# A change to a kernel

A Trainium2 kernel in raw Bass. Each change is traced through the code before it is run; then its result is given, and at the end why.

## The inputs

From the reference program:

~~~python
kernel_name = 'mk_gps_d1_gnn_r32_a1e355'
~~~

The reference program's inputs, by name, type and shape:

~~~text
x: float32 [3125, 256]
src: int32 [50000]
dst: int32 [50000]
edge_weight: float32 [50000]
L0_gnn_W: float32 [512, 256]
L0_gnn_b: float32 [256]
L0_mix_w_qkv: float32 [768, 256, 5]
L0_mix_bn_gamma: float32 [768]
L0_mix_bn_beta: float32 [768]
L0_mix_w_dw: float32 [768, 1, 5]
L0_mix_w_pw: float32 [768, 32, 1]
L0_mix_w_res: float32 [256, 512, 1]
L0_mix_b_res: float32 [256]
L0_ffn_Wr: float32 [256, 8]
L0_ffn_br: float32 [8]
L0_ffn_ln_g: float32 [8, 256]
L0_ffn_ln_b: float32 [8, 256]
L0_ffn_W1: float32 [8, 256, 1024]
L0_ffn_b1: float32 [8, 1024]
L0_ffn_W2: float32 [8, 1024, 256]
L0_ffn_b2: float32 [8, 256]
~~~

## The kernel

This version passes the check below. Parts that the changes do not touch are left out, as marked.

~~~python
from contextlib import ExitStack
import numpy as np
import concourse.bass as bass
from concourse import mybir
ALU = mybir.AluOpType
ACT = mybir.ActivationFunctionType
AX = mybir.AxisListType.X
F32 = mybir.dt.float32
BF16 = mybir.dt.bfloat16
F16 = mybir.dt.float16
I32 = mybir.dt.int32
ds = bass.ds
N, C, E = 3125, 256, 50000
T = 125
NT = N // T
EC = E // T
KC = 20
NK = EC // KC
GE = 8
GCOL = 3
NQ = GCOL * GE
NF = 6
EG = 128 // GE
KG = (KC * T + NT * (GE - 1)) // GE
assert NK * KC == EC and KG <= GCOL * 128
EB = (NK * KG + NT * (EG - 1)) // EG
BQ = 112
ZA = 15
assert EB <= 4 * BQ
SPARE = 4 * BQ * EG
MID = float(KG * GE // 2)
Q3 = 768
OC = Q3 // 128
NG = 16
TC = 500
NE, H = 8, 1024
TB = (2 * N + NE * 127) // 128
ZW = C + NE
LC = 5
ROUND = 12582912.0
CEIL = 127.0 / 128 - 0.5 + 1.0 / 256
# ... lines 42 to 48 stand in the diff
GT = 32
SEG = NT + 3
def up(n):
    return (n - 1.0) / n - 0.5 + 0.5 / n
def down(n):
    return -0.5 + 0.5 / n
LN_EPS = 1e-5
MAXNORM = float(np.float32(1.0 - 1e-5))
REACH = float(np.arctanh(np.float64(MAXNORM)))
# ... lines 58 to 60 left out
def need(eng, sem, count):
    if isinstance(count, int) and count <= 0:
        return
    eng.wait_ge(sem, count)
def over(eng, count, ring, body, ahead=0, peel=1):
    last = (count - ahead) // ring
# ... lines 67 to 76 left out
def build(nc, io):
    with ExitStack() as ctx:
        def sb(name, shape, dt=F32):
            return ctx.enter_context(nc.sbuf_tensor(name, shape, dt))
        def sem(name):
            return ctx.enter_context(nc.semaphore(name))
        A = sb("arena_a", [128, OC * N])
        CC = sb("arena_c", [128, NT * C + 2 * N + GR * C])
        D = sb("arena_d", [128, 4 * H])
        ED = sb("arena_e", [128, 4 * H])
        X = sb("x", [128, NT, C])
# ... lines 88 to 93 left out
        def cutter(area):
            at = [0]
            def cut(n, dt=F32):
                a = area[:, at[0]:at[0] + n]
                at[0] += n
                return a if dt == F32 else a.bitcast(dt)
            return cut
        HC = A[:, :].rearrange("p (j n) -> p j n", j=OC)
        W1 = A[:, 0:NE * 2 * H].rearrange("p (e k h) -> p e k h", e=NE, k=2)
        b2s = A[0:3, NE * 2 * H:NE * 2 * H + NE * C // 2].bitcast(BF16).rearrange("p (e c) -> p e c", e=NE)
        ACC = CC[0:T, 2 * N:2 * N + NT * C].rearrange("p (t c) -> p t c", t=NT)
        S = CC[:, 0:2 * N]
        HT = S.rearrange("p (k n) -> p k n", k=2)
# ... lines 107 to 109 left out
        cut = cutter(small)
        iota, ident, tri, ones = [cut(128) for _ in range(4)]
        pcol = cut(1)
        jcol = cut(4)
        bg = cut(C)
# ... lines 115 to 121 left out
        b1c = [cut(8) for _ in range(2)]
        ones3 = cut(64, BF16)
        (rstd, s1, nrm, sq_h, sq_s, cc_, epsc, zbias, o2, f2, tmpa, tmpb, tmpc, rz, wgt1, wgt2, scl, hbias, rs1,
# ... lines 125 to 142 stand in the diff
        ybuf = [cut(C)[0:T, :] for _ in range(2)] + [R[0:T, 2700 + C * s:2700 + C * s + C] for s in range(YB - 2)]
        cut = cutter(ED)
# ... lines 145 to 151 stand in the diff
        cut = cutter(ED)
        recs_raw = cut(4 * 128 * NF // 2, BF16)[0:BQ, :].rearrange("p (q e f) -> p q e f", q=4, f=NF)
        wcols = cut(4 * BQ)
        gix = cut(4 * BQ, I32)
        rowb = cut(2 * BQ, BF16)
        cut = cutter(ED)
        hot = [cut(T * 4, BF16).rearrange("p (n c) -> p n c", c=8) for _ in range(2)]
        cut = cutter(ED[:, 2656:])
# ... lines 160 to 166 stand in the diff
        etile = cut(4)[0:BQ, :]
        epack = cut(1)[0:BQ, :]
        etile_i = cut(1, I32)[0:BQ, :]
        assert 4 * 64 + EC // 2 + 2 * EC + NK * GCOL * NT + 4 * NT + 6 <= GR * C
        cut = cutter(R[:, GR * C - 256:])
        ident_b, tri_b, ones_b = [cut(64, BF16) for _ in range(3)]
        ident_h = cut(64, F16)
        cut = cutter(R)
        pa, pb = [cut(EC)[0:T, :] for _ in range(2)]
        e_q = cut(EC // 2, BF16)[0:T, :]
# ... lines 177 to 186 stand in the diff
        wq = cut(2 * Q3).rearrange("p (k c) -> p k c", k=2)
        bd = cut(OC * 128).rearrange("p (j c) -> p j c", j=OC)
        wres = cut(4 * C).rearrange("p (k c) -> p k c", k=4)
        bres = cut(C)[0:T, :]
        iota_g = D[:, 4096 - T * 4:4096].bitcast(BF16).rearrange("p (n c) -> p n c", c=8)
        cut = cutter(D)
        oT = [cut(500).rearrange("p (k n) -> p k n", k=4) for _ in range(2)]
        osq = cut(512)[0:T, :]
        cut = cutter(bn)
        dw, gamma, beta, bna, bnb, bnt = [cut(OC) for _ in range(6)]
        bst = cut(42 * OC).rearrange("p (j i k) -> p j i k", j=OC, i=7)
        bmv = cut(2 * OC).rearrange("p (j k) -> p j k", j=OC)
        cut = cutter(S)
# ... lines 200 to 205 left out
        cut = cutter(D)
        bhi, bmid, blo = [cut(C // 2, BF16)[0:NE, :] for _ in range(3)]
        zT = [cut(2 * T).rearrange("p (k n) -> p k n", k=2) for _ in range(2)]
        cut = cutter(D)
        lists = [cut(2 * LC * 64, BF16)[0:T, :].rearrange("p (i n) -> p i n", i=2 * LC) for _ in range(2)]
        owner = [cut(3 * LC * TB, BF16)[0:T, :].rearrange("p (i f b) -> p i f b", i=2 * LC, f=3) for _ in range(2)]
        cut = cutter(D)
# ... lines 213 to 215 left out
        cut = cutter(A[:, NE * (2 * H + C // 2):])
        xeT = [cut(2 * 128).rearrange("p (k n) -> p k n", k=2) for _ in range(2)]
        ysb = [cut(C) for _ in range(2)]
        cut = cutter(ED)
# ... lines 220 to 229 left out
        cut = cutter(bn)
# ... lines 231 to 236 left out
        ps = ctx.enter_context(nc.psum_tensor("ps", [128, 8, 512], F32))
# ... lines 238 to 240 left out
        ld_src, ld_edges, ld_w, ld_bd = sem("ld_src"), sem("ld_edges"), sem("ld_w"), sem("ld_bd")
        ld_x = [sem(f"ld_x{u}") for u in range(5)]
        ld_g = sem("ld_g")
        zeroed, bd_zeroed = sem("zeroed"), sem("bd_zeroed")
        filled = sem("filled")
        pool_c = sem("pool_c")
        dve_step, pool_step = sem("dve_step"), sem("pool_step")
        row_in = sem("row_in")
        row_out = sem("row_out")
        act_go = sem("act_go")
# ... lines 251 to 259 stand in the diff
        e_scat, e_tr, e_rec = sem("edge_scattered"), sem("edge_transposed"), sem("edge_records")
        etile_ready, tile_row_in = sem("etile_ready"), sem("tile_row_in")
        ln_ready, hb_ready = sem("ln_ready"), sem("hb_ready")
        tp_done, tp_evac = sem("tp_done"), sem("tp_evac")
        y_mm, y_ready, acc_ready, acc_init = sem("y_mm"), sem("y_ready"), sem("acc_ready"), sem("acc_init")
        y_out = [sem(f"y_stored{k}") for k in range(YB)]
        qk_mm, qk_act, qk_dve = sem("qk_mm"), sem("qk_act"), sem("qk_dve")
        bn_ready, hc_ready, bd_ready = sem("bn_ready"), sem("hc_ready"), sem("bd_ready")
# ... lines 268 to 270 left out
        recs_in = sem("recs_in")
# ... lines 272 to 289 left out
        def _(sp):
# ... lines 291 to 294 left out
            for half in range(2):
                sp.dma_start(gnn2[:, :, C * half:C * half + C],
                             io["gnn_W"][C * half:C * half + C, :].rearrange("(k p) c -> p k c", k=2)).then_inc(ld_g, 16)
            sp.dma_start(bg[0:T, :], io["gnn_b"].partition_broadcast(T)).then_inc(ld_g, 16)
            sp.wait_ge(zeroed, 1)
            sp.dma_start(io["rec_d"][0:SPARE, :].rearrange("(p j) f -> p (j f)", p=BQ), zero[0:BQ, :].bitcast(BF16)).then_inc(filled, 16)
            sp.dma_start(Wr, io["Wr"].rearrange("(k p) e -> p k e", p=128)).then_inc(ld_w, 16)
            sp.dma_start(br[0:T, :], io["br"].partition_broadcast(T)).then_inc(ld_w, 16)
            sp.dma_start(b1T, io["b1T"]).then_inc(ld_w, 16)
            sp.dma_start(lng, io["ln_gT"].rearrange("(k p) e -> p k e", p=128)).then_inc(ld_w, 16)
            sp.dma_start(lnb, io["ln_bT"].rearrange("(k p) e -> p k e", p=128)).then_inc(ld_w, 16)
            y_t = io["y_d"].rearrange("(t p) c -> p t c", p=T)
# ... lines 307 to 328 stand in the diff
            sp.wait_ge(ft_ready, 1)
            for e in range(3):
# ... lines 331 to 337 left out
            for e in range(NE):
                sp.dma_start(W1[:, e, :, :], io["W1"][e].rearrange("(k p) h -> p k h", p=128)).then_inc(w1_in, 16)
# ... lines 340 to 358 left out
        def _(pool):
            P = nc.gpsimd
            count = [0]
            def chain(ins):
                count[0] += 1
                ins.then_inc(pool_step, 1)
                pool.wait_ge(pool_step, count[0])
# ... lines 366 to 368 left out
            P.iota(jcol, [[1, 4]], base=0, channel_multiplier=4, allow_small_or_imprecise_dtypes=True).then_inc(pool_c, 1)
            P.iota(lval, [[128, GCOL]], base=0, channel_multiplier=1, allow_small_or_imprecise_dtypes=True).then_inc(pool_c, 1)
            P.iota(spare.rearrange("p k g -> p (k g)"), [[128, NK * GCOL]], base=SPARE, channel_multiplier=1,
                   allow_small_or_imprecise_dtypes=True).then_inc(pool_c, 1)
            P.iota(iota_c, [[1, 128], [0, KC]], base=0, channel_multiplier=0, allow_small_or_imprecise_dtypes=True).then_inc(pool_c, 1)
            P.iota(iota_g, [[1, T], [0, 8]], base=0, channel_multiplier=0, allow_small_or_imprecise_dtypes=True).then_inc(pool_c, 1)
            pool.wait_ge(ld_edges, 32)
            pool.wait_ge(e_bits, 2)
            P.tensor_copy(field[:, 1, :], bits_a)
            P.tensor_copy(field[:, 0, :], bits_b)
            chain(P.tensor_copy(field[:, 3, :], w_e))
            chain(P.tensor_tensor(w_e, w_e, field[:, 3, :], ALU.subtract))
            chain(P.tensor_copy(field[:, 4, :], w_e))
            P.tensor_tensor(field[:, 5, :], w_e, field[:, 4, :], ALU.subtract).then_inc(e_field, 1)
            kt = "p (k t) -> p k t"
            gfirst_k = gfirst.rearrange(kt, k=NK)
            koff_k, delta_k = koff.rearrange(kt, k=NK), delta.rearrange(kt, k=NK)
# ... lines 386 to 428 stand in the diff
            for b in range(EB):
                need(pool, g_mm, b - GR + 1)
                pool.indirect_dma_start(ring[:, b % GR, :], None, io["y_d"],
                                        bass.IndirectOffsetOnAxis(gix[:, b:b + 1], 0)).then_inc(gth[b % GR], 16)
# ... lines 433 to 435 left out
            for t in range(ZA, NT):
                P.tensor_scalar(X[0:T, t, :], X[0:T, t, :], rz[:, t:t + 1], zbias[:, t:t + 1], ALU.mult, ALU.add).then_inc(z_put2, 1)
# ... lines 438 to 440 left out
            def fetch_tokens(b):
                need(pool, m_xt, b - 3)
                need(pool, m_wc, b - 3)
                pool.indirect_dma_start(xsb[b % 4], None, io["z_d"],
                                        bass.IndirectOffsetOnAxis(fetch[:, b:b + 1], 0)).then_inc(xs_in[b % 4], 16)
            for b in range(3):
                fetch_tokens(b)
            for b in range(TB):
# ... lines 449 to 452 left out
                pool.indirect_dma_start(io["out"], bass.IndirectOffsetOnAxis(home[:, b:b + 1], 0), ysb[b % 2], None,
                                        compute_op=ALU.add, oob_is_err=True).then_inc(added, 16)
# ... lines 455 to 467 stand in the diff
                need(pe, tp_evac, t - 1)
                for k in range(2):
                    mm = nc.tensor.transpose(ps[:, 4 - 2 * (t % 2), 128 * k:128 * k + T],
                                             hb[t % 2][:, 128 * k:128 * k + 128], ident[0:T, 0:T])
                mm.then_inc(tp_done, 1)
            def nodes(t):
                pe.wait_ge(tp_evac, t + 1)
                need(pe, y_ready, t - 2)
                need(pe, acc_ready, t - 2)
# ... lines 477 to 495 stand in the diff
                for c in range(KC):
# ... lines 497 to 504 stand in the diff
                for q in range(4):
                    mm = nc.tensor.transpose(psb[:, f, 128 * q:128 * q + BQ], recs_raw[:, q, :, f], ident_b[0:BQ, 0:BQ])
            mm.then_inc(e_tr, 1)
            pe.wait_ge(e_rec, 3)
            pe.wait_ge(y_ready, NT)
            pe.wait_ge(acc_ready, NT)
# ... lines 511 to 516 left out
            pe.wait_ge(ld_w, 16 * 11)
            def project(n):
# ... lines 519 to 521 left out
                for k in range(2):
                    mm = nc.tensor.matmul(ps[:, j, 0:w], wq[:, k, 128 * j:128 * j + 128], HT[:, k, i * TC:i * TC + w],
# ... lines 524 to 531 left out
            def channel_rows(t):
# ... lines 533 to 535 left out
                for j in range(OC):
                    mm = nc.tensor.transpose(psf[0:T, 128 * j:128 * j + 128], HC[:, j, T * t:T * t + T], ident)
                mm.then_inc(p_h, 1)
            def channel_sums(t):
                pe.wait_ge(bd_ready, 1)
                need(pe, a_s, t)
                for j in range(OC):
                    mm = nc.tensor.matmul(psf[0:T, 1024 + 128 * j:1152 + 128 * j], HC[:, j, T * t:T * t + T], bd[:, j, :],
                                          start=True, stop=True)
                mm.then_inc(p_s, 1)
            def mix_transpose(t):
                pe.wait_ge(v_at, 5 * (t + 1))
                need(pe, a_oT, t)
                for k in range(4):
                    mm = nc.tensor.transpose(ps[:, 4, 128 * k:128 * k + T], o[t % 2][:, 128 * k:128 * k + 128], ident[0:T, 0:T])
# ... lines 551 to 601 left out
            for g in range(NT // LC):
# ... lines 603 to 605 left out
                for i in range(2 * LC):
                    mm = nc.tensor.matmul(ps[:, 2, 0:2 * TB], lists[g % 2][:, i, :],
# ... lines 608 to 613 left out
            def ex_x(b, s, r):
                pe.wait_ge(xs_in[s], 16 * (r + 1))
                need(pe, m_xe, 2 * b)
                for k in range(2):
                    mm = nc.tensor.transpose(ps[:, 6, 128 * k:128 * k + 128], xsb[s][:, 128 * k:128 * k + 128], ident)
                mm.then_inc(m_xt, 1)
            def ex_1(b, s):
# ... lines 621 to 623 left out
                for j in range(8):
                    for k in range(2):
                        mm = nc.tensor.matmul(psf[:, 1024 * s + 128 * j:1024 * s + 128 * j + 128],
# ... lines 627 to 629 left out
            def ex_2(b, s, e):
# ... lines 631 to 634 left out
                for k in range(8):
                    mm = nc.tensor.matmul(out, gel[s][:, 128 * k:128 * k + 128], W2[:, ds(e, 1), k, :], start=False, stop=(k == 7))
                mm.then_inc(m_g2, 1)
# ... lines 638 to 650 left out
        @block.scalar
        def _(act):
# ... lines 653 to 660 stand in the diff
            nc.scalar.activation(tmpb, tmpa, ACT.Sqrt).then_inc(row_out, 1)
            act.wait_ge(row_in, 3)
# ... lines 663 to 665 left out
            def make_h(t):
                need(act, tp_done, t - 1)
                nc.scalar.activation(hb[t % 2], X[0:T, t, :], ACT.Identity, bias=hbias[:, t:t + 1],
                                     scale=scl[:, t:t + 1]).then_inc(hb_ready, 1)
            def turn_out(t):
                act.wait_ge(tp_done, t + 1)
                nc.scalar.activation(HT[:, :, T * t:T * t + T],
                                     ps[:, 4 - 2 * (t % 2), 0:256].rearrange("p (k n) -> p k n", k=2)[:, :, 0:T],
                                     ACT.Copy).then_inc(tp_evac, 1)
            def nodes_out(t):
                act.wait_ge(y_mm, t + 1)
# ... lines 677 to 686 stand in the diff
                    turn_out(t + 1)
# ... lines 688 to 698 stand in the diff
                if b >= EB:
                    return
                act.wait_ge(hot_ready, b // 8 + 1)
                need(act, g_mm, b - SR + 1)
                nc.scalar.activation(sel[b % SR], hot[b // 8 % 2][:, :, b % 8], ACT.Copy, scale=wcols[:, b:b + 1]).then_inc(selm, 1)
            def project_out(n):
                i, j = n // OC, n % OC
                w = min(TC, N - i * TC)
                act.wait_ge(qk_mm, n + 1)
                nc.scalar.activation(HC[:, j, i * TC:i * TC + w], ps[:, j, 0:w], ACT.Copy).then_inc(qk_act, 1)
# ... lines 709 to 816 left out
            def gelu(b, s, r):
# ... lines 818 to 820 left out
                for j in range(8):
                    ins = nc.scalar.activation(gel[s % 2][:, 128 * j:128 * j + 128],
# ... lines 823 to 835 left out
        def _(v):
            V = nc.vector
            count = [0]
            def chain(ins):
                count[0] += 1
                ins.then_inc(dve_step, 1)
                v.wait_ge(dve_step, count[0])
# ... lines 843 to 845 left out
            v.wait_ge(pool_c, 2)
            V.tensor_scalar(tri, iota, pcol, None, ALU.is_gt)
            V.tensor_scalar(tri_b, iota, pcol, None, ALU.is_gt)
            V.tensor_scalar(ident_b, iota, pcol, None, ALU.is_equal)
            V.tensor_scalar(ident_h, iota, pcol, None, ALU.is_equal)
            V.tensor_scalar(ident, iota, pcol, None, ALU.is_equal)
            v.wait_ge(ld_src, 16)
# ... lines 853 to 865 stand in the diff
            V.tensor_scalar(bits_b, dst_i, -128, None, ALU.bitwise_and).then_inc(e_bits, 1)
            for u in range(5):
# ... lines 868 to 871 left out
            def layer_aggr():
                chain(V.tensor_tensor(tmpa, stats[:, :, 2], stats[:, :, 5], ALU.add))
                V.tensor_tensor(mean_, stats[:, :, 1], stats[:, :, 4], ALU.add)
                chain(V.tensor_tensor(tmpb, stats[:, :, 1], stats[:, :, 4], ALU.subtract))
# ... lines 876 to 880 left out
            v.sem_inc(row_in, 1)
            tk = "p (t k) -> p t k"
# ... lines 883 to 888 left out
            V.scalar_tensor_tensor(tmpa, tmpa, float(C), rstd, ALU.mult, ALU.mult).then_inc(row_in, 1)
            v.wait_ge(e_pre, 1)
# ... lines 891 to 893 left out
            gcum_k, gfirst_k = gcum.rearrange(kt, k=NK), gfirst.rearrange(kt, k=NK)
# ... lines 895 to 901 left out
            chain(V.tensor_copy(koff.rearrange(kt, k=NK), ng_kt))
            V.tensor_tensor_scan(gcum2, ng, ng, 0.0, ALU.add, ALU.max)
            chain(V.tensor_tensor_scan(gcum, koff, koff, 0.0, ALU.add, ALU.max))
# ... lines 905 to 910 stand in the diff
            chain(V.tensor_scalar(sq_s, sq_s, 1.0, None, ALU.add))
            chain(V.reciprocal(nrm, nrm))
            v.wait_ge(row_out, 3)
            chain(V.scalar_tensor_tensor(s1, tmpc, 0.5, nrm, ALU.mult, ALU.mult))
            chain(V.tensor_tensor(sq_s, sq_s, s1, ALU.subtract))
            chain(V.tensor_scalar(tmpb, tmpb, 0.05, None, ALU.is_lt))
            chain(V.tensor_tensor(sq_s, sq_s, tmpb, ALU.mult))
            chain(V.tensor_tensor(s1, s1, sq_s, ALU.add))
# ... lines 919 to 973 stand in the diff
                need(v, e_mm, k - 1)
                V.tensor_tensor(hotp[h], e_p[:, cols].unsqueeze(1).to_broadcast([T, 128, KC]), iota_c, ALU.is_equal)
                chain(V.tensor_tensor(hotq[h], e_q[:, cols].unsqueeze(1).to_broadcast([T, NQ, KC]), iota_c[:, 0:NQ, :], ALU.is_equal))
                V.tensor_tensor(hotf[h].rearrange("p (f q) c -> p f q c", f=NF), hotq[h].unsqueeze(1).to_broadcast([T, NF, NQ, KC]),
# ... lines 978 to 995 stand in the diff
            chain(V.tensor_tensor(w4, w4, psb[:, 5, :, :], ALU.add))
            v.wait_ge(gix_ready, 1)
            v.sem_inc(e_rec, 3)
            def hots(n):
# ... lines 1000 to 1002 left out
                V.tensor_tensor(hot[n % 2], rowb[:, 8 * n:8 * n + 8].unsqueeze(1).to_broadcast([128, T, 8]), iota_g,
                                ALU.is_equal).then_inc(hot_ready, 1)
# ... lines 1005 to 1011 stand in the diff
                    return
                packed = v.value_load(tile_row[0:1, b // 4:b // 4 + 1], min_val=0, max_val=32 ** 4 - 1)
# ... lines 1014 to 1029 left out
            def project_stats(n):
                i, j = n // OC, n % OC
                w = min(TC, N - i * TC)
                v.wait_ge(qk_act, n + 1)
                V.bn_stats(bst[:, j, i, :], HC[:, j, i * TC:i * TC + w]).then_inc(qk_dve, 1)
# ... lines 1035 to 1040 stand in the diff
            v.wait_ge(qk_dve, OC * 7)
            for j in range(OC):
                ins = V.bn_aggr(bmv[:, j, :], bst[:, j, :, :].rearrange("p i k -> p (i k)"))
            chain(ins)
# ... lines 1045 to 1047 left out
            chain(V.tensor_tensor(bna, bna, gamma, ALU.mult))
            chain(V.tensor_tensor(bnb, bmv[:, :, 0], bna, ALU.mult))
            V.tensor_tensor(bnb, beta, bnb, ALU.subtract).then_inc(bn_ready, 1)
# ... lines 1051 to 1075 left out
            for s in range(SEG):
                lo, hi = mark(s), mark(s + 1)
# ... lines 1078 to 1269 left out
def kernel(x, src, dst, edge_weight, L0_gnn_W, L0_gnn_b, L0_mix_w_qkv, L0_mix_bn_gamma, L0_mix_bn_beta,
# ... lines 1271 to 1282 left out
    arrays, io = {}, {}
# ... lines 1284 to 1286 left out
        io[name] = nc.dram_tensor("in_" + name, a.shape, mybir.dt.from_np(a.dtype), kind="ExternalInput").ap()
    io["out"] = nc.dram_tensor("out", (N + 128, C), F32, kind="ExternalOutput").ap()
    io["y_d"] = nc.dram_tensor("y_d", (N, C), F32, kind="Internal").ap()
    io["rec_d"] = nc.dram_tensor("rec_d", (SPARE + NK * GCOL * 128, GE * NF), BF16, kind="Internal").ap()
    io["z_d"] = nc.dram_tensor("z_d", (N, ZW), F32, kind="Internal").ap()
    build(nc, io)
    return run_bass_kernel_spmd(nc, [arrays], core_ids=[0]).results[0]["out"][0:N]
~~~

## The check

Each version is built for the chip and then run in the instruction-level simulator with its race detector on. The run must end, and the outputs must be finite and agree with the reference within bounds. A version can fail by a data race, a semaphore race, a deadlock, NaN or inf, wrong values, a read of memory that it has not written, or a refusal by the build. The simulator fills memory that was never written with NaN and refuses most reads of bytes that still belong to an earlier tile.

## Change 1, to the kernel above

~~~diff
--- before.py
+++ after.py
@@ -42,7 +42,8 @@
 FLOOR = -0.5 + 1.0 / 256
 SR = 8
 YB = 5
-BIAS = (12, 18)
+AHEAD = 6
+KL = KG - (GCOL - 1) * 128 + 2
 GP = 2
 G0 = GP * OC * 7
 G1 = G0 + 18
@@ -125,18 +126,19 @@
          root) = [cut(NT)[0:T, :] for _ in range(20)]
         stats = cut(NT * 6)[0:T, :].rearrange("p (t k) -> p t k", t=NT)
         mean_, var_ = [cut(NT)[0:T, :] for _ in range(2)]
-        rank = A[0:T, 0:NT * EC].rearrange("p (t c) -> p t c", t=NT)
-        member = A[0:T, NT * EC:NT * EC + NT * EC // 2].bitcast(BF16).rearrange("p (t c) -> p t c", t=NT)
+        prod = A[0:T, 0:NT * EC // 2].bitcast(F16).rearrange("p (t c k) -> p t c k", t=NT, c=KC)
+        cut = cutter(A[:, NT * EC // 2:])
+        same = cut((KC - 1) * EC // 2, BF16)[0:T, :].rearrange("p (s n) -> p s n", s=KC - 1)
+        tile_c = cut(EC // 2, BF16)[0:T, :]
+        pc = cut(EC)[0:T, :]
+        member = A[0:T, NT * EC:NT * EC + NT * EC // 2].bitcast(BF16).rearrange("p (t c k) -> p t c k", t=NT, c=KC)
         cut = cutter(A)
         hotq = [cut(NQ * KC // 2, BF16)[0:T, :].rearrange("p (q c) -> p q c", c=KC) for _ in range(2)]
         hotf = [cut(NF * NQ * KC // 2, BF16)[0:T, :].rearrange("p (n c) -> p n c", c=KC) for _ in range(2)]
         cut = cutter(A[:, 15000:])
         src_i, dst_i = [cut(EC, I32)[0:T, :] for _ in range(2)]
         w_e, src_f, tile_f, e1 = [cut(EC)[0:T, :] for _ in range(4)]
-        fold1 = S[0:T, 0:NT * NK * KC // 4].bitcast(BF16).rearrange("p (n c) -> p n c", c=KC // 2)
         zero = S[:, 3750:3750 + SPARE // BQ * GE * NF // 2]
-        cut = cutter(A[:, 15000:])
-        prod = [cut(1000, F16)[0:T, :].rearrange("p (t c) -> p t c", c=EC) for _ in range(2)]
         cut = cutter(A[:, 15000:])
         hotp = [cut(64 * KC, BF16)[0:T, :].rearrange("p (n c) -> p n c", c=KC) for _ in range(2)]
         hb = [cut(C)[0:T, :] for _ in range(2)]
@@ -145,7 +147,7 @@
         field = cut(NF * EC // 2, BF16)[0:T, :].rearrange("p (f c) -> p f c", f=NF)
         iota_c = cut(128 * KC // 2, BF16)[0:T, :].rearrange("p (n c) -> p n c", c=KC)
         staged = cut(NK * GCOL * GE * NF // 2)
-        ebase, enext = staged[0:T, 0:NT * NK], staged[0:T, NT * NK:2 * NT * NK]
+        ebase = staged[0:T, 0:NT * NK // 2].bitcast(F16)
         stage = staged.bitcast(BF16).rearrange("p (k g n) -> p k g n", k=NK, g=GCOL)
         didx = cut(NK * GCOL, I32)
         tile_row = cut(BQ, I32)
@@ -160,7 +162,6 @@
         sel = [cut(T) for _ in range(SR)]
         sel_f = ED[:, 2656:2656 + 4 * BQ]
         cut = cutter(R)
-        tile_b = cut(EC // 2, BF16)[0:T, :]
         bits_a, bits_b = [cut(EC, I32)[0:T, :] for _ in range(2)]
         gcmp = cut(NK * GCOL * NT).rearrange("p (k g t) -> p k g t", k=NK, g=GCOL)
         ecmp = cut(4 * NT)[0:BQ, :].rearrange("p (q t) -> p q t", q=4)
@@ -177,10 +178,9 @@
         e_p = bn[0:T, 40:40 + EC // 2].bitcast(BF16)
         cut = cutter(D)
         ng, gcum, gcum2, gfirst, koff, delta = [cut(NT * NK) for _ in range(6)]
-        pc = gcum[0:T, 0:EC]
         tot_b = cut(NT * NK // 2, BF16)[0:T, :]
         lval = cut(GCOL)
-        dest, over_, spare = [cut(NK * GCOL).rearrange("p (k g) -> p k g", k=NK) for _ in range(3)]
+        dest, over_, spare, keep = [cut(NK * GCOL).rearrange("p (k g) -> p k g", k=NK) for _ in range(4)]
         ktot = cut(NK)
         gtile, nblk, bcum = [cut(NT) for _ in range(3)]
         cut = cutter(D)
@@ -251,9 +251,9 @@
         mix_added, m_gb = sem("mixing_added"), sem("m_gb")
         mixed = sem("mixed")
         ft_ready, f2_ready = sem("ft_ready"), sem("f2_ready")
-        e_tile, e_mem, e_cast, e_field = sem("edge_tiles"), sem("edge_members"), sem("edge_members_cast"), sem("edge_fields")
-        e_bits, e_offs, e_first = sem("edge_bits"), sem("edge_offsets"), sem("edge_first_rows")
-        e_half, e_cnt, e_totb, e_pre = sem("edge_folded"), sem("edge_counts"), sem("edge_counts_copied"), sem("edge_prefixes")
+        e_tile, e_mem, e_pairs, e_field = sem("edge_tiles"), sem("edge_members"), sem("edge_pairs"), sem("edge_fields")
+        e_bits, e_offs = sem("edge_bits"), sem("edge_offsets")
+        e_cnt, e_totb, e_pre = sem("edge_counts"), sem("edge_counts_copied"), sem("edge_prefixes")
         e_groups, e_small = sem("edge_groups"), sem("edge_tile_totals")
         e_prod, e_slot = sem("edge_products"), sem("edge_slots_summed")
         e_dest, e_hot, e_mm, e_stage = sem("edge_dest"), sem("edge_hot"), sem("edge_sort_mm"), sem("edge_staged")
@@ -307,22 +307,23 @@
             for t in range(NT):
                 sp.wait_ge(y_ready, t + 1)
                 sp.dma_start(y_t[:, t, :], ybuf[t % YB]).then_inc(y_out[t % YB], 16)
-            sp.wait_ge(etile_ready, 1)
-            sp.dma_start(tile_row[0:1, :], etile_i).then_inc(tile_row_in, 16)
-            sp.wait_ge(e_dest, 1)
-            sp.dma_start(wq, io["w_qT"].rearrange("(k p) c -> p k c", p=128)).then_inc(ld_w, 16)
-            sp.dma_start(dw, io["w_dw"]).then_inc(ld_w, 16)
-            sp.dma_start(gamma, io["bn_gamma"]).then_inc(ld_w, 16)
-            sp.dma_start(beta, io["bn_beta"]).then_inc(ld_w, 16)
-            sp.dma_start(wres, io["w_resT"].rearrange("(k p) c -> p k c", p=128)).then_inc(ld_w, 16)
-            sp.dma_start(bres, io["b_res"].partition_broadcast(T)).then_inc(ld_w, 16)
+                if t == AHEAD + 4:
+                    sp.wait_ge(etile_ready, 1)
+                    sp.dma_start(tile_row[0:1, :], etile_i).then_inc(tile_row_in, 16)
+                    sp.wait_ge(e_dest, 1)
+                    sp.dma_start(wq, io["w_qT"].rearrange("(k p) c -> p k c", p=128)).then_inc(ld_w, 16)
+                    sp.dma_start(dw, io["w_dw"]).then_inc(ld_w, 16)
+                    sp.dma_start(gamma, io["bn_gamma"]).then_inc(ld_w, 16)
+                    sp.dma_start(beta, io["bn_beta"]).then_inc(ld_w, 16)
+                    sp.dma_start(wres, io["w_resT"].rearrange("(k p) c -> p k c", p=128)).then_inc(ld_w, 16)
+                    sp.dma_start(bres, io["b_res"].partition_broadcast(T)).then_inc(ld_w, 16)
+            sp.wait_ge(e_scat, 16 * NK * GCOL)
+            sp.dma_start(recs_raw.rearrange("p q e f -> p q (e f)"),
+                         io["rec_d"][0:SPARE, :].rearrange("(q p g) n -> p q (g n)", q=4, p=BQ)).then_inc(recs_in, 16)
             sp.wait_ge(bd_zeroed, 1)
             for a in range(4):
                 sp.dma_start(bd[32 * a:32 * a + 32, :, 32 * a:32 * a + 32],
                              io["w_pwT"].rearrange("k (j a c) -> k j a c", j=OC, a=4)[:, :, a, :]).then_inc(ld_bd, 16)
-            sp.wait_ge(e_scat, 16 * NK * GCOL)
-            sp.dma_start(recs_raw.rearrange("p q e f -> p q (e f)"),
-                         io["rec_d"][0:SPARE, :].rearrange("(q p g) n -> p q (g n)", q=4, p=BQ)).then_inc(recs_in, 16)
             sp.dma_start(b2f, io["b2"]).then_inc(b_in, 16)
             def load_w2(e):
                 sp.dma_start(W2[:, e, :, :], io["W2"][e].rearrange("(k p) c -> p k c", p=128)).then_inc(w2_in, 16)
@@ -386,43 +387,32 @@
             ng_k, gcum2_k = [a.rearrange("p (t k) -> p k t", t=NT) for a in (ng, gcum2)]
             pool.wait_ge(e_groups, 1)
             pool.wait_ge(pool_c, 7)
+            l3 = lval.unsqueeze(1).to_broadcast([128, NK, GCOL])
+            for g in range(GCOL):
+                P.tensor_scalar(gcmp[:, :, g, :], gfirst_k, lval[:, g:g + 1], None, ALU.is_le)
+                last = P.tensor_scalar(over_[:, :, g], ktot, lval[:, g:g + 1], None, ALU.is_le)
+            chain(last)
+            P.tensor_scalar(keep, over_, -1.0, 1.0, ALU.mult, ALU.add)
+            chain(P.tensor_tensor(spare, spare, l3, ALU.subtract))
+            chain(P.tensor_tensor(spare, spare, over_, ALU.mult))
+            P.tensor_tensor(spare, spare, l3, ALU.add)
             chain(P.tensor_tensor(delta_k, gcum2_k, ng_k, ALU.subtract))
             chain(P.tensor_tensor(delta_k, delta_k, gfirst_k, ALU.subtract))
-            pool.wait_ge(ld_g, 48)
-            def add_bias(t):
-                pool.wait_ge(acc_ready, t + 1)
-                P.tensor_tensor(ACC[:, t, :], ACC[:, t, :], bg[0:T, :], ALU.add).then_inc(acc_init, 1)
-            for t in range(BIAS[0]):
-                add_bias(t)
             pool.wait_ge(e_small, 1)
             chain(P.tensor_tensor(delta_k, delta_k, nblk.unsqueeze(1).to_broadcast([128, NK, NT]), ALU.add))
             P.tensor_copy(koff_k[:, :, 0:1], delta_k[:, :, 0:1])
             chain(P.tensor_tensor(koff_k[:, :, 1:NT], delta_k[:, :, 1:NT], delta_k[:, :, 0:NT - 1], ALU.subtract))
-            for g in range(GCOL):
-                P.tensor_scalar(gcmp[:, :, g, :], gfirst_k, lval[:, g:g + 1], None, ALU.is_le)
-                last = P.tensor_scalar(over_[:, :, g], ktot, lval[:, g:g + 1], None, ALU.is_le)
-            chain(last)
             P.tensor_tensor(gcmp, gcmp, koff_k.unsqueeze(2).to_broadcast([128, NK, GCOL, NT]), ALU.mult).then_inc(e_offs, 1)
-            pool.wait_ge(e_first, 1)
-            l3 = lval.unsqueeze(1).to_broadcast([128, NK, GCOL])
-            chain(P.tensor_tensor(dest, dest, l3, ALU.add))
-            chain(P.tensor_tensor(spare, spare, dest, ALU.subtract))
-            chain(P.tensor_tensor(spare, spare, over_, ALU.mult))
-            chain(P.tensor_tensor(dest, dest, spare, ALU.add))
-            P.tensor_copy(didx.rearrange("p (k g) -> p k g", k=NK), dest).then_inc(e_dest, 1)
-            for t in range(BIAS[0], BIAS[1]):
-                add_bias(t)
             pool.wait_ge(e_dest, 1)
-            pool.wait_ge(etile_ready, 1)
-            P.memset(bd, 0.0).then_inc(bd_zeroed, 1)
             pool.wait_ge(filled, 16)
             for k in range(NK):
                 pool.wait_ge(e_stage, k + 1)
                 for g in range(GCOL):
-                    pool.indirect_dma_start(io["rec_d"], bass.IndirectOffsetOnAxis(didx[:, GCOL * k + g:GCOL * k + g + 1], 0),
-                                            stage[:, k, g, :], None).then_inc(e_scat, 16)
-            for t in range(BIAS[1], NT):
-                add_bias(t)
+                    m = 128 if g + 1 < GCOL else KL
+                    pool.indirect_dma_start(io["rec_d"], bass.IndirectOffsetOnAxis(didx[0:m, GCOL * k + g:GCOL * k + g + 1], 0),
+                                            stage[0:m, k, g, :], None).then_inc(e_scat, 16)
+            pool.wait_ge(etile_ready, 1)
+            P.memset(bd, 0.0).then_inc(bd_zeroed, 1)
             for k in range(YB):
                 pool.wait_ge(y_out[k], 16 * len(range(k, NT, YB)))
             pool.wait_ge(gix_ready, 1)
@@ -455,13 +445,23 @@
             pool.wait_ge(added, 16 * TB)
         @block.tensor
         def _(pe):
-            pe.wait_ge(e_half, 1)
-            for c in range(KC // 2):
-                mm = nc.tensor.matmul(ps[0:T, 0, 0:NT * NK], ident_b[0:T, 0:T], fold1[:, :, c], start=(c == 0), stop=(c == KC // 2 - 1))
+            pe.wait_ge(e_mem, 1)
+            for c in range(KC):
+                mm = nc.tensor.matmul(ps[0:T, 0, 0:NT * NK], ident_b[0:T, 0:T], member[:, :, c, :], start=(c == 0), stop=(c == KC - 1))
             mm.then_inc(e_cnt, 1)
+            pe.wait_ge(e_pairs, 1)
+            for d in range(1, KC):
+                lo = NK * d if d > 1 else 0
+                nc.tensor.matmul(ps[0:T, 3, lo:EC], ident_b[0:T, 0:T], same[:, d - 1, lo:EC], start=(d == 1), stop=False)
             pe.wait_ge(e_totb, 1)
             nc.tensor.matmul(ps[0:T, 1, 0:NT * NK], tri_b[0:T, 0:T], tot_b, start=True, stop=True)
             nc.tensor.matmul(ps[:, 2, 0:NT * NK], ones_b[0:T, :], tot_b, start=True, stop=True).then_inc(e_pre, 1)
+            for u in range(5):
+                pe.wait_ge(e_prod, u + 1)
+                for t in range(5 * u, 5 * u + 5):
+                    mm = nc.tensor.matmul(ps[0:T, 3, 0:EC], ident_h[0:T, 0:T], prod[:, t, :, :].rearrange("p c k -> p (c k)"),
+                                          start=False, stop=(t == NT - 1))
+            mm.then_inc(e_slot, 1)
             pe.wait_ge(ld_g, 48)
             def turn(t):
                 pe.wait_ge(hb_ready, t + 1)
@@ -477,19 +477,13 @@
                 for k in range(2):
                     mm = nc.tensor.matmul(ps[0:T, 5 + t % 3, :], HT[:, k, T * t:T * t + T], gnn2[:, k, :], start=(k == 0), stop=(k == 1))
                 mm.then_inc(y_mm, 1)
-            def sum_slots(u):
-                pe.wait_ge(e_prod, u + 1)
-                for t in range(5):
-                    mm = nc.tensor.matmul(ps[0:T, 3, 0:EC], ident_h[0:T, 0:T], prod[u % 2][:, t, :], start=(u == 0 and t == 0),
-                                          stop=(u == 4 and t == 4))
-                mm.then_inc(e_slot, 1)
-            turn(0)
-            for t in range(NT):
+            def tile(t):
                 if t + 1 < NT:
                     turn(t + 1)
                 nodes(t)
-                if t in (17, 18, 20, 21, 22):
-                    sum_slots((17, 18, 20, 21, 22).index(t))
+            turn(0)
+            for t in range(AHEAD):
+                tile(t)
             for k in range(NK):
                 pe.wait_ge(e_hot, k + 1)
                 need(pe, e_stage, k - 1)
@@ -497,8 +491,9 @@
                     mm = nc.tensor.matmul(ps[:, k % 2, 0:NF * NQ], hotp[k % 2][:, :, c], hotf[k % 2][:, :, c],
                                           start=(c == 0), stop=(c == KC - 1))
                 mm.then_inc(e_mm, 1)
+                if AHEAD + k < NT:
+                    tile(AHEAD + k)
             pe.wait_ge(e_stage, NK)
-            pe.wait_ge(e_slot, 5)
             pe.wait_ge(recs_in, 16)
             psb = psf[:, 0:NF * 256].bitcast(BF16).rearrange("p (f n) -> p f n", f=NF)
             for f in range(NF):
@@ -653,8 +648,6 @@
             act.dma_start(src_i, io["src"].rearrange("(p c) -> p c", p=T)).then_inc(ld_src, 16)
             act.dma_start(dst_i, io["dst"].rearrange("(p c) -> p c", p=T)).then_inc(ld_edges, 16)
             act.dma_start(w_e, io["edge_weight"].rearrange("(p c) -> p c", p=T)).then_inc(ld_edges, 16)
-            act.wait_ge(e_mem, 1)
-            nc.scalar.activation(rank, member, ACT.Copy).then_inc(e_cast, 1)
             act.wait_ge(row_in, 1)
             nc.scalar.activation(nrm, tmpa, ACT.Sqrt).then_inc(row_out, 1)
             act.wait_ge(row_in, 2)
@@ -677,10 +670,7 @@
                 need(act, y_out[t % YB], 16 * (t // YB))
                 nc.scalar.activation(ybuf[t % YB], ps[0:T, 5 + t % 3, C:2 * C], ACT.Copy, scale=rs1[:, t:t + 1]).then_inc(y_ready, 1)
                 nc.scalar.activation(ACC[:, t, :], ps[0:T, 5 + t % 3, 0:C], ACT.Copy, scale=rs1[:, t:t + 1]).then_inc(acc_ready, 1)
-            make_h(0)
-            make_h(1)
-            turn_out(0)
-            for t in range(NT):
+            def tile(t):
                 if t + 2 < NT:
                     make_h(t + 2)
                 if t + 1 < NT:
@@ -688,11 +678,17 @@
                 nodes_out(t)
             def stage_out(k):
                 act.wait_ge(e_mm, k + 1)
-                act.wait_ge(e_dest, 1)
                 nc.scalar.activation(stage[:, k, :, :].rearrange("p g (e f) -> p f (g e)", f=NF),
                                      ps[:, k % 2, 0:NF * NQ].rearrange("p (f q) -> p f q", f=NF), ACT.Copy).then_inc(e_stage, 1)
+            make_h(0)
+            make_h(1)
+            turn_out(0)
+            for t in range(AHEAD):
+                tile(t)
             for k in range(NK):
                 stage_out(k)
+                if AHEAD + k < NT:
+                    tile(AHEAD + k)
             act.wait_ge(gix_ready, 1)
             act.wait_ge(e_rec, 3)
             def select(b):
@@ -853,13 +849,14 @@
             chain(V.tensor_copy(src_f, src_i))
             chain(V.tensor_scalar(e1, src_f, 1.0 / T, down(T), ALU.mult, ALU.add))
             chain(V.tensor_scalar(tile_f, e1, ROUND, -ROUND, ALU.add, ALU.add))
-            chain(V.tensor_copy(tile_b, tile_f))
+            chain(V.tensor_copy(tile_c.rearrange("p (c k) -> p k c", c=KC), tile_f.rearrange("p (k c) -> p k c", k=NK)))
             for t in range(NT):
-                hit = V.tensor_scalar(member[:, t, :], tile_b, float(t), None, ALU.is_equal)
-            chain(hit)
-            v.sem_inc(e_mem, 1)
-            m4 = member.rearrange("p t (k c) -> p (t k) c", c=KC)
-            V.tensor_tensor(fold1, m4[:, :, 0:KC // 2], m4[:, :, KC // 2:KC], ALU.add).then_inc(e_half, 1)
+                hit = V.tensor_scalar(member[:, t, :, :].rearrange("p c k -> p (c k)"), tile_c, float(t), None, ALU.is_equal)
+            hit.then_inc(e_mem, 1)
+            V.memset(same[:, 0, 0:NK], 0.0)
+            for d in range(1, KC):
+                pair_ = V.tensor_tensor(same[:, d - 1, NK * d:EC], tile_c[:, NK * d:EC], tile_c[:, 0:EC - NK * d], ALU.is_equal)
+            pair_.then_inc(e_pairs, 1)
             V.scalar_tensor_tensor(field[:, 2, :], tile_f, -float(T), src_f, ALU.mult, ALU.add).then_inc(e_field, 1)
             v.wait_ge(ld_edges, 32)
             V.tensor_scalar(bits_a, dst_i, 127, None, ALU.bitwise_and).then_inc(e_bits, 1)
@@ -905,6 +902,27 @@
             chain(V.tensor_tensor(gfirst, gcum, koff, ALU.subtract))
             chain(V.tensor_tensor(gfirst_k[:, 1:NK, :], gfirst_k[:, 1:NK, :],
                                   gcum_k[:, 0:NK - 1, NT - 1:NT].to_broadcast([128, NK - 1, NT]), ALU.subtract))
+            ng_last = gcum_k[:, :, NT - 1]
+            V.tensor_copy(ktot[:, 0:1], ng_last[:, 0:1])
+            chain(V.tensor_tensor(ktot[:, 1:NK], ng_last[:, 1:NK], ng_last[:, 0:NK - 1], ALU.subtract))
+            chain(V.tensor_scalar(koff.rearrange(tk, t=NT), gfirst.rearrange("p (k t) -> p t k", k=NK), float(GE), -MID,
+                                  ALU.mult, ALU.add))
+            chain(V.tensor_tensor(ebase, koff[0:T, :], ps[0:T, 1, 0:NT * NK], ALU.add))
+            v.sem_inc(e_groups, 1)
+            for u in range(5):
+                V.tensor_tensor(prod[:, 5 * u:5 * u + 5, :, :], member[:, 5 * u:5 * u + 5, :, :],
+                                ebase.rearrange(tk, t=NT)[:, 5 * u:5 * u + 5, :].unsqueeze(2).to_broadcast([T, 5, KC, NK]),
+                                ALU.mult).then_inc(e_prod, 1)
+            tl = gcum2.rearrange(tk, t=NT)[:, :, NK - 1]
+            V.tensor_copy(gtile[:, 0:1], tl[:, 0:1])
+            chain(V.tensor_tensor(gtile[:, 1:NT], tl[:, 1:NT], tl[:, 0:NT - 1], ALU.subtract))
+            chain(V.tensor_scalar(nblk, gtile, 1.0 / EG, up(EG), ALU.mult, ALU.add))
+            chain(V.tensor_scalar(nblk, nblk, ROUND, -ROUND, ALU.add, ALU.add))
+            chain(V.tensor_tensor_scan(bcum, nblk, nblk, 0.0, ALU.add, ALU.max))
+            chain(V.tensor_tensor(nblk, bcum, nblk, ALU.subtract))
+            chain(V.tensor_tensor(gtile, tl, gtile, ALU.subtract))
+            chain(V.scalar_tensor_tensor(nblk, nblk, float(EG), gtile, ALU.mult, ALU.subtract))
+            v.sem_inc(e_small, 1)
             chain(V.tensor_tensor(sq_h, tmpb, tmpb, ALU.mult))
             chain(V.tensor_scalar(sq_s, sq_h, 0.2, 1.0 / 3, ALU.mult, ALU.add))
             chain(V.tensor_tensor(sq_s, sq_s, sq_h, ALU.mult))
@@ -919,55 +937,32 @@
             chain(V.tensor_tensor(scl, rstd, s1, ALU.mult))
             V.reciprocal(rs1, s1)
             V.scalar_tensor_tensor(hbias, mean_, -1.0, scl, ALU.mult, ALU.mult).then_inc(ln_ready, 1)
-            chain(V.tensor_scalar(koff.rearrange(tk, t=NT), gfirst.rearrange("p (k t) -> p t k", k=NK), float(GE), None, ALU.mult))
-            chain(V.tensor_tensor(ebase, koff[0:T, :], ps[0:T, 1, 0:NT * NK], ALU.add))
-            chain(V.tensor_tensor(enext, ebase, tot_b, ALU.add))
-            chain(V.tensor_tensor(ebase[:, 1:NT * NK], ebase[:, 1:NT * NK], enext[:, 0:NT * NK - 1], ALU.subtract))
-            v.sem_inc(e_groups, 1)
-            v.wait_ge(e_cast, 1)
-            starts = rank.rearrange("p t (k c) -> p (t k) c", c=KC)[:, :, 0]
-            chain(V.tensor_tensor(starts, starts, ebase, ALU.add))
-            rank_f = rank.rearrange("p t c -> p (t c)")
-            member_f = member.rearrange("p t c -> p (t c)")
-            V.tensor_tensor_scan(rank_f, rank_f, member_f, 0.0, ALU.add, ALU.max).then_inc(dve_step, 1)
-            count[0] += 1
-            ng_last = gcum_k[:, :, NT - 1]
-            tl = gcum2.rearrange(tk, t=NT)[:, :, NK - 1]
-            V.tensor_copy(ktot[:, 0:1], ng_last[:, 0:1])
-            V.tensor_tensor(ktot[:, 1:NK], ng_last[:, 1:NK], ng_last[:, 0:NK - 1], ALU.subtract)
-            V.tensor_copy(gtile[:, 0:1], tl[:, 0:1])
-            chain(V.tensor_tensor(gtile[:, 1:NT], tl[:, 1:NT], tl[:, 0:NT - 1], ALU.subtract))
-            chain(V.tensor_scalar(nblk, gtile, 1.0 / EG, up(EG), ALU.mult, ALU.add))
-            chain(V.tensor_scalar(nblk, nblk, ROUND, -ROUND, ALU.add, ALU.add))
-            chain(V.tensor_tensor_scan(bcum, nblk, nblk, 0.0, ALU.add, ALU.max))
-            chain(V.tensor_tensor(nblk, bcum, nblk, ALU.subtract))
-            chain(V.tensor_tensor(gtile, tl, gtile, ALU.subtract))
-            chain(V.scalar_tensor_tensor(nblk, nblk, float(EG), gtile, ALU.mult, ALU.subtract))
-            v.sem_inc(e_small, 1)
+            def slots(lo, hi):
+                cols = slice(KC * lo, KC * hi)
+                chain(V.tensor_scalar(pa.rearrange("p (k c) -> p k c", k=NK)[:, lo:hi, :],
+                                      ps[0:T, 3, 0:EC].rearrange("p (c k) -> p k c", c=KC)[:, lo:hi, :], MID, None, ALU.add))
+                chain(V.tensor_scalar(pb[:, cols], pa[:, cols], 1.0 / GE, down(GE), ALU.mult, ALU.add))
+                chain(V.tensor_scalar(pb[:, cols], pb[:, cols], ROUND, -ROUND, ALU.add, ALU.add))
+                chain(V.tensor_scalar(pc[:, cols], pb[:, cols], 1.0 / 128, down(128), ALU.mult, ALU.add))
+                chain(V.tensor_scalar(pc[:, cols], pc[:, cols], ROUND, -ROUND, ALU.add, ALU.add))
+                V.scalar_tensor_tensor(e_p[:, cols], pc[:, cols], -128.0, pb[:, cols], ALU.mult, ALU.add)
+                chain(V.scalar_tensor_tensor(pa[:, cols], pb[:, cols], -float(GE), pa[:, cols], ALU.mult, ALU.add))
+                chain(V.scalar_tensor_tensor(e_q[:, cols], pc[:, cols], float(GE), pa[:, cols], ALU.mult, ALU.add))
+            def block_tiles():
+                nb = BQ
+                v.wait_ge(pool_c, 7)
+                chain(V.tensor_tensor(ecmp, jcol[0:nb, :].unsqueeze(2).to_broadcast([nb, 4, NT]),
+                                      bcum[0:nb, :].unsqueeze(1).to_broadcast([nb, 4, NT]), ALU.is_ge))
+                chain(V.tensor_reduce(etile, ecmp, AX, ALU.add))
+                chain(V.tensor_scalar(etile, etile, NT - 1.0, None, ALU.min))
+                chain(V.tensor_copy(epack, etile[:, 3:4]))
+                for q in (2, 1):
+                    chain(V.scalar_tensor_tensor(epack, epack, 32.0, etile[:, q:q + 1], ALU.mult, ALU.add))
+                V.scalar_tensor_tensor(etile_i, epack, 32.0, etile[:, 0:1], ALU.mult, ALU.add).then_inc(etile_ready, 1)
+            v.wait_ge(e_slot, 1)
             v.wait_ge(e_field, 2)
-            for u in range(5):
-                need(v, e_slot, u - 1)
-                V.scalar_tensor_tensor(prod[u % 2].rearrange("p t c -> p (t c)"), rank_f[:, 5 * EC * u:5 * EC * (u + 1)], -MID,
-                                       member_f[:, 5 * EC * u:5 * EC * (u + 1)], ALU.add, ALU.mult).then_inc(e_prod, 1)
-            nb = BQ
             v.wait_ge(pool_c, 7)
-            chain(V.tensor_tensor(ecmp, jcol[0:nb, :].unsqueeze(2).to_broadcast([nb, 4, NT]),
-                                  bcum[0:nb, :].unsqueeze(1).to_broadcast([nb, 4, NT]), ALU.is_ge))
-            chain(V.tensor_reduce(etile, ecmp, AX, ALU.add))
-            chain(V.tensor_scalar(etile, etile, NT - 1.0, None, ALU.min))
-            chain(V.tensor_copy(epack, etile[:, 3:4]))
-            for q in (2, 1):
-                chain(V.scalar_tensor_tensor(epack, epack, 32.0, etile[:, q:q + 1], ALU.mult, ALU.add))
-            V.scalar_tensor_tensor(etile_i, epack, 32.0, etile[:, 0:1], ALU.mult, ALU.add).then_inc(etile_ready, 1)
-            v.wait_ge(e_slot, 5)
-            chain(V.tensor_scalar(pa, ps[0:T, 3, 0:EC], MID - 1.0, None, ALU.add))
-            chain(V.tensor_scalar(pb, pa, 1.0 / GE, down(GE), ALU.mult, ALU.add))
-            chain(V.tensor_scalar(pb, pb, ROUND, -ROUND, ALU.add, ALU.add))
-            chain(V.tensor_scalar(pc, pb, 1.0 / 128, down(128), ALU.mult, ALU.add))
-            chain(V.tensor_scalar(pc, pc, ROUND, -ROUND, ALU.add, ALU.add))
-            V.scalar_tensor_tensor(e_p, pc, -128.0, pb, ALU.mult, ALU.add)
-            chain(V.scalar_tensor_tensor(pa, pb, -float(GE), pa, ALU.mult, ALU.add))
-            chain(V.scalar_tensor_tensor(e_q, pc, float(GE), pa, ALU.mult, ALU.add))
+            slots(0, 2)
             for k in range(NK):
                 cols = slice(KC * k, KC * k + KC)
                 h = k % 2
@@ -978,18 +973,22 @@
                                 field[:, :, cols].unsqueeze(2).to_broadcast([T, NF, NQ, KC]), ALU.mult).then_inc(e_hot, 1)
                 if k == 0:
                     v.wait_ge(e_offs, 1)
-                    V.tensor_reduce(dest, gcmp, AX, ALU.add).then_inc(e_first, 1)
-            v.wait_ge(ld_w, 16 * 11)
-            v.wait_ge(ld_bd, 64)
-            for j in range(OC):
-                ins = V.tensor_scalar(bd[:, j, :], bd[:, j, :], dw[:, j:j + 1], None, ALU.mult)
-            ins.then_inc(bd_ready, 1)
+                    chain(V.tensor_reduce(dest, gcmp, AX, ALU.add))
+                    chain(V.tensor_tensor(dest, dest, keep, ALU.mult))
+                    V.tensor_tensor(didx.rearrange("p (k g) -> p k g", k=NK), dest, spare, ALU.add).then_inc(e_dest, 1)
+                    slots(2, NK)
+                if k == 2:
+                    block_tiles()
+            v.wait_ge(ld_g, 48)
+            v.wait_ge(acc_ready, NT)
+            v.wait_ge(e_scat, 16 * NK * GCOL)
+            V.tensor_tensor(ACC, ACC, bg[0:T, :].unsqueeze(1).to_broadcast([T, NT, C]), ALU.add).then_inc(acc_init, 1)
             v.wait_ge(e_tr, 1)
             psb = psf[:, 0:NF * 256].bitcast(BF16).rearrange("p (f q n) -> p f q n", f=NF, q=4)[:, :, :, 0:BQ]
             w4, row4, gix4 = [a.rearrange("p (q n) -> p q n", q=4) for a in (wcols, rowb, gix)]
             high4 = sel_f.rearrange("p (q n) -> p q n", q=4)
+            chain(V.tensor_copy(high4, psb[:, 0, :, :]))
             V.tensor_copy(row4, psb[:, 2, :, :])
-            V.tensor_copy(high4, psb[:, 0, :, :])
             chain(V.tensor_copy(w4, psb[:, 3, :, :]))
             V.tensor_tensor(gix4, high4, psb[:, 1, :, :], ALU.add).then_inc(gix_ready, 1)
             chain(V.tensor_tensor(w4, w4, psb[:, 4, :, :], ALU.add))
@@ -1005,7 +1004,7 @@
             hots(0)
             hots(1)
             v.wait_ge(tile_row_in, 16)
-            v.wait_ge(acc_init, NT)
+            v.wait_ge(acc_init, 1)
             rows = {}
             def digits(b):
                 if b % 4 or b >= EB:
@@ -1035,6 +1034,12 @@
             for n in range(7 * OC):
                 if n >= 1:
                     project_stats(n - 1)
+                if n == 2 * OC:
+                    v.wait_ge(ld_w, 16 * 11)
+                    v.wait_ge(ld_bd, 64)
+                    for j in range(OC):
+                        ins = V.tensor_scalar(bd[:, j, :], bd[:, j, :], dw[:, j:j + 1], None, ALU.mult)
+                    ins.then_inc(bd_ready, 1)
                 for b in range(GP * n, GP * n + GP):
                     add_sums(b)
             project_stats(7 * OC - 1)
~~~

### Trace

1. The diff in order, no judgement.
 - Constants: BIAS goes, AHEAD = 6 and KL are new.
 - Arena A: rank goes. prod becomes F16 at the start of A, same, tile_c and pc follow at NT*EC//2, member is viewed as (t, c, k). fold1 goes from S.
 - ED: ebase becomes F16 in staged, enext goes.
 - R: tile_b is dropped ahead of bits_a, bits_b, gcmp, ecmp.
 - D: pc leaves, keep is added.
 - Semaphores: e_cast, e_first, e_half go, e_pairs comes, and e_slot now counts to 1.
 - SP: the tile_row and weight loads move to t == AHEAD + 4. recs_in moves before bd.
 - Pool: add_bias goes, keep and spare are precomputed, the scatter is cut to KL rows.
 - PE: counts come from member, pair and prod sums go into bank 3, tiles interleave with sorting.
 - ACT: the rank cast goes, tiles interleave with stage_out.
 - DVE: member, same, prod, slots, block_tiles, didx, one bias add, bd scaling at n == 2*OC.

2. Constants: EC = 400, KC = 20, NK = 20, NT*NK = 500. KG = 2675 // 8 = 334, so KL = 334 - 256 + 2 = 80. In column g = 2 the last real group is row 333 - 256 = 77. Rows 80 to 127 could only go to spare rows, and those rows are outside `rec_d[0:SPARE]`. The cut loses nothing.

3. A, in fp32 columns: prod 0..5000, same 5000..8800 (19*200), tile_c 8800..9000, pc 9000..9400, member 10000..15000. hotq and hotf take 0..3360, inside prod. Their first write follows `v.wait_ge(e_slot, 1)`, raised by the last matmul that reads prod. hotp at 15000..17560 covers src_i, dst_i and w_e. `v.wait_ge(e_field, 2)` precedes it, and both increments (Pool's last field write and DVE's own) are past the last reads. A holds 18750 columns and hb ends at 18072. These overlaps are ordered.

4. D: six arrays of 500 reach 3000, tot_b 3250, lval 3253, four arrays of 60 reach 3493, ktot 3513, and gtile, nblk, bcum reach 3588. iota_g starts at 4096 - 500 = 3596, so keep fits. Loads wq, wres and bres overwrite these. SP first waits etile_ready (bcum read) and e_dest (dest, keep, spare read), and e_dest follows e_offs, after which Pool reads none of them. Closed.

5. Slot arithmetic. ebase holds 8*gfirst - MID plus the prefix, with MID = 1336, so values stay within about 1340 and are exact in F16 (integers to 2048). For d = 1 the matmul covers columns 0..400 of same, whose first NK columns are memset to 0. For d = 19, lo = 380 and columns 380..400 are written. The first matmul has start=True over all 400 columns of bank 3, the rest accumulate. `slots` adds MID. The value is the start plus the number of earlier equals, so the old -1.0 is rightly gone.

6. didx. Pool makes keep = 1 - over and spare = (spare - l3)*over + l3. DVE takes dest*keep + spare. With over = 0 this is dest + l3, with over = 1 the spare row. Agrees with the removed formula, and each dependent Pool step is chained before the use.

7. Deadlock around SP's new block. At t = 10 SP waits for etile_ready, set after the k = 2 hot planes. These need e_mm >= 1 only. Tile 10 runs after k = 4 on PE and ACT. PE's e_stage need is for k - 1 and Pool's scatter waits only on e_stage, e_dest and filled. ACT at t = 15 needs the store of t = 10, issued before the block. No cycle.

8. PSUM: sorting uses banks 0 and 1, turns 4 and 2, nodes 5 to 7, slots 3. The DVE reads of banks 0 to 2 for counts precede ln_ready, which the turns depend on through hb. Bank 3 has no other writer in the loop. The record transposes in banks 0 to 2 follow e_stage NK. Closed.

9. R, with tile_b gone. The first layout is `bits_a, bits_b = [cut(EC, I32)...]` at 0..400 and 400..800, then `gcmp = cut(NK * GCOL * NT)` at 800..2300. The overlay restarts with `cut = cutter(R)`: `pa, pb` at 0..400 and 400..800, then `e_q = cut(EC // 2, BF16)` at 800..1000. Before the change tile_b pushed bits to 200..1000 and gcmp to 1000..2500, so e_q lay over bits_b alone. Now e_q and gcmp share columns 800..1000 on partitions 0..124. Does some wait keep their lifetimes apart?

10. DVE calls `slots(0, 2)` before the k loop. Its last line writes `e_q[:, cols]` with cols 0..40, fp32 columns 800..820 of R. Waits ahead of it are e_slot 1 (PE), e_field 2 (Pool's early field work, before gcmp), pool_c 7 (iotas). None follows a gcmp write. Pool writes gcmp by `P.tensor_scalar(gcmp[:, :, g, :], ...)` after e_groups, and by the final multiply carrying e_offs after e_small. Group k = 0, g = 0 is columns 800..825, so 800..820 is written by both engines. DVE's `v.wait_ge(e_offs, 1)` comes inside k == 0, after the e_q write and after hotq reads e_q.

11. Is there an order the other way, Pool after DVE's e_q? Pool waits only for e_groups and e_small, both raised before slots. So no. The overview page of the Trainium skill says that engines run in parallel and are ordered only through semaphores, and unsynced concurrent access to the same memory is a hazard. The pair is unordered both ways.

12. Values under either timing: if Pool finishes first, the e_q write replaces gcmp terms for t = 0..19 of k = 0, g = 0, and `V.tensor_reduce(dest, gcmp, ...)` sums them into wrong destinations. If Pool multiplies later, it works on e_q bits as an operand or overwrites e_q of chunk 1. slots(2, NK) writes 820..1000 after the chained reduce and is harmless. Wrong rows would come next, behind the race.

13. The remaining bias add waits acc_ready NT and ld_g, and bd scaling waits both loads; nothing competing appears there. The forecast is a data race in R between Pool's gcmp writes and DVE's first e_q write, present on every schedule as a missing order; wrong values rank second.

Verdict before the run: it fails with a data race (chance of passing: 4 in 100).

### Result

The version failed with a data race.

~~~text
RaceCondition: Single-core race (core 0)
WRITE(arena_c) without proper synchronization with prior op WRITE(arena_c) which is Pool instruction #20, but this WRITE is only synchronized with Pool instructions through #19.
Prior Instruction I-208 :  PL TensorScalarPtr wait:S[pool_c]>=7 out=[dt.float32@arena_c_set+13450:[[16490, 128], [75, 20], [1, 25]]] in=[dt.float32@arena_d_set+1500:[[4096, 128], [1, 500]], dt.float32@arena_d_set+3250:[[4096, 128], [1, 1]]] op0=AluOpType.is_le reverse0=False op1=AluOpType.bypass reverse1=False apply_transpose=False is_tensor_scalar_addr=False is_scalar_tensor_tensor=False is_tensor_tensor_scan=False negate_second_output=False 
Current Instruction I-10125 : DVE TensorScalarPtr wait:S[dve_step]>=50 out=[dt.bfloat16@arena_c_set+26900:[[32980, 125], [1, 40]]] in=[dt.float32@arena_a_set+9000:[[18750, 125], [1, 40]], 8, dt.float32@arena_c_set+12650:[[16490, 125], [1, 40]]] op0=AluOpType.mult reverse0=False op1=AluOpType.add reverse1=False apply_transpose=False is_tensor_scalar_addr=False is_scalar_tensor_tensor=True is_tensor_tensor_scan=False negate_second_output=False  update:S[dve_step]++1
~~~

## Trying a fix

Steps 9 to 12 already found it: the prior write is Pool #20, the first `gcmp` `is_le` at `arena_c` 13450, fp32 column 800 of `R`; the current one is DVE's `e_q` write at BF16 offset 26900, the same byte, with Pool known only through #19.

~~~diff
--- before.py
+++ after.py
@@ -164,4 +164,5 @@
         cut = cutter(R)
         bits_a, bits_b = [cut(EC, I32)[0:T, :] for _ in range(2)]
+        e_q = cut(EC // 2, BF16)[0:T, :]
         gcmp = cut(NK * GCOL * NT).rearrange("p (k g t) -> p k g t", k=NK, g=GCOL)
         ecmp = cut(4 * NT)[0:BQ, :].rearrange("p (q t) -> p q t", q=4)
@@ -175,5 +176,4 @@
         cut = cutter(R)
         pa, pb = [cut(EC)[0:T, :] for _ in range(2)]
-        e_q = cut(EC // 2, BF16)[0:T, :]
         e_p = bn[0:T, 40:40 + EC // 2].bitcast(BF16)
         cut = cutter(D)
~~~

`e_q` keeps columns 800 to 1000 of `R`, and `gcmp` moves to 1000 to 2500, so Pool and DVE no longer share bytes there. `ecmp` and the three small tiles end at 2606, below `ybuf` at 2700, and the printed assert still counts these 200 columns. `pa` and `pb` stay over the bits, behind `e_field`. No wait changes, so no new deadlock. The risk left is a second fault that the early stop hid, perhaps in left-out lines. Chance of passing: 83 in 100.

The patched version passed the check.

The run confirms that the reported race is gone and that this program passes in the simulator; the patched version was not run on a chip. The patch cures the fault: `e_q` and `gcmp` get separate bytes and no wait is added. It gives up only the 200 columns of `R` that dropping `tile_b` had freed; `tile_c` stays in `A`. By the printed layouts, cutting `e_q` after `etile_i`, at columns 2406 to 2606, would also keep the two apart; that was not run.

## Why change 1 failed

The deciding rule, from the Trainium skill's overview page, is that engines are ordered only through semaphores. Before the change, `tile_b` kept `gcmp` above `e_q`, which lay over `bits_b` alone, behind `e_field`.

A chip would be harmed (not run): if `gcmp` is written first, `e_q` spoils it before the reduce. If Pool's compare or multiply comes later, it destroys `e_q` of chunk 1, which is read only after `e_offs`.

The trace in hindsight. Steps 9 and 10 decided it, and they hold.

Step 1 is false in "prod becomes F16": `prod` was F16 before, and only its place and shape change. Step 3 is false in "both increments" being past the last reads: DVE raises its own `e_field` before `bits_a` and `bits_b` read `dst_i`. Pool's increment does cover those reads, since it follows `pool.wait_ge(e_bits, 2)`, so the step's conclusion stands. Step 6 is false in "each dependent Pool step is chained before the use": the final `P.tensor_tensor(spare, spare, l3, ALU.add)` is unchained, and DVE's use is guarded by `e_offs`. Step 7 is false in "These need e_mm >= 1 only": the k = 2 planes also stand behind `v.wait_ge(e_offs, 1)` of k == 0. Step 11 is false in "Pool waits only for e_groups and e_small": `pool_c` 7 and `pool_step` also apply, though neither comes from DVE.

The pass of the patched version supports the deadlock and PSUM closures of steps 7 and 8 in the simulator.

To carry over. When a cut is removed from one layout of a shared arena, recompute every later offset in it and compare these with the other layouts of that arena, then look for a semaphore ordering each new overlap between engines.
